# A change to a kernel

A Trainium2 kernel in raw Bass. Each change is traced through the code before it is run; then its result is given, and at the end why.

## The inputs

From the reference program:

~~~python
kernel_name = 'mk_early_fusion_d4_tok_img1024_r4_90a0c4'
~~~

The reference program's inputs, by name, type and shape:

~~~text
x: float32 [8, 256, 256, 1]
txt: float32 [8, 77, 256]
L0_tok_Wa: float32 [1024, 1]
L0_tok_ba: float32 [1]
L0_tok_Wd1: float32 [3072, 3]
L0_tok_bd1: float32 [3]
L0_tok_Wd2: float32 [12288, 3]
L0_tok_bd2: float32 [3]
L0_tok_Wd3: float32 [49152, 3]
L0_tok_bd3: float32 [3]
L0_attn_ln_g: float32 [256]
L0_attn_ln_b: float32 [256]
L0_attn_Wq: float32 [256, 256]
L0_attn_bq: float32 [256]
L0_attn_Wk: float32 [256, 256]
L0_attn_bk: float32 [256]
L0_attn_Wv: float32 [256, 256]
L0_attn_bv: float32 [256]
L0_ffn_wf: float32 [256, 256]
L0_ffn_uf: float32 [256, 256]
L0_ffn_bf: float32 [256]
L0_ffn_wi: float32 [256, 256]
L0_ffn_ui: float32 [256, 256]
L0_ffn_bi: float32 [256]
L0_ffn_wc: float32 [256, 256]
L0_ffn_uc: float32 [256, 256]
L0_ffn_bc: float32 [256]
L0_ffn_wo: float32 [256, 256]
L0_ffn_uo: float32 [256, 256]
L0_ffn_bo: float32 [256]
L0_ffn_in_c: float32 [256]
L1_attn_w_qkva: float32 [768, 256]
L1_attn_gamma: float32 [256]
L1_ffn_qweights: int32 [6, 256, 256]
L1_ffn_scales: float32 [6, 256, 16]
L1_ffn_biases: float32 [6, 256]
L1_ffn_lora_a: float32 [6, 32, 256]
L1_ffn_lora_b: float32 [6, 256, 32]
L1_ffn_ln_gamma: float32 [3, 256]
L1_ffn_ln_beta: float32 [3, 256]
L2_attn_Wq: float32 [256, 256]
L2_attn_bq: float32 [256]
L2_attn_Wk: float32 [256, 256]
L2_attn_bk: float32 [256]
L2_attn_Wv: float32 [256, 256]
L2_attn_bv: float32 [256]
L2_ffn_Wr: float32 [256, 8]
L2_ffn_br: float32 [8]
L2_ffn_W1: float32 [8, 256, 1024]
L2_ffn_W2: float32 [8, 1024, 256]
L3_attn_Wq: float32 [128, 1024]
L3_attn_Wk: float32 [128, 256]
L3_attn_Wv: float32 [128, 256]
L3_attn_Wo: float32 [1024, 256]
L3_attn_q_phase_angle: float32 [16]
L3_attn_alibi_log_slopes: float32 [16]
L3_ffn_W_sw: float32 [256, 8]
L3_ffn_b_sw: float32 [8]
L3_ffn_W1: float32 [8, 256, 1024]
L3_ffn_b1: float32 [8, 1024]
L3_ffn_W2: float32 [8, 1024, 256]
L3_ffn_b2: float32 [8, 256]
~~~

## The kernel

This version passes the check below. Parts that the changes do not touch are left out, as marked.

~~~python
from contextlib import ExitStack
import concourse.bass as bass
from concourse import mybir
F32 = mybir.dt.float32
F32R = mybir.dt.float32r
BF16 = mybir.dt.bfloat16
I32 = mybir.dt.int32
U32 = mybir.dt.uint32
ALU = mybir.AluOpType
ACT = mybir.ActivationFunctionType
AX = mybir.AxisListType
B = 8
T = 333
TT = 111
NT = 3
NTILES = B * NT
D = 256
KT = 2
IMG = 256
# ... lines 20 to 25 stand in the diff
WIDX = {n: i for i, n in enumerate(WNAMES)}
CNAMES = ["a_g", "a_b", "a_bq", "a_bk", "f_bf", "f_bi", "f_bc", "f_bo", "f_c0", "s_g", "q_g0", "q_g1",
          "q_g2", "q_b0", "q_b1", "q_b2", "q_c0", "q_c1", "q_c2", "m_bq", "m_bk"]
CIDX = {n: i for i, n in enumerate(CNAMES)}
RNAMES = ["a_bv", "m_bv", "q_0", "q_1", "q_2"]
RIDX = {n: i for i, n in enumerate(RNAMES)}
class Shared:
    def __init__(self, nc, ctx, ins):
        sb = lambda name, shape, dt=F32: ctx.enter_context(nc.sbuf_tensor(name, shape, dt))
        self.nc, self.ins = nc, ins
        self.h = sb("h", [TT, NTILES, D])
        self.mv = sb("mv", [TT, NTILES, 2])
        self.rs = sb("rs", [TT, NTILES])
        self.moments = sb("moments", [TT, NT, 6])
        self.batch_mv = sb("batch_mv", [TT, NT, 2])
        self.var_eps = sb("var_eps", [TT, NT])
        self.ident = sb("ident", [128, 128])
        self.eps = sb("eps", [128, NTILES])
        self.mhalf = sb("mhalf", [128, NTILES])
    def early(self, ctx):
        sb = lambda name, shape: ctx.enter_context(self.nc.sbuf_tensor(name, shape, F32))
        self.cols = sb("cols", [128, len(CNAMES), KT])
# ... lines 48 to 53 stand in the diff
    def col(self, name, k):
        return self.cols[:, CIDX[name], k:k + 1]
    def row(self, name):
        return self.rows[:, RIDX[name], :]
# ... lines 58 to 66 left out
def batch_stats(nc, vector, sh, b, src=None, dst=None):
    v = nc.vector
    src = sh.h if src is None else src
    dst = sh.mv if dst is None else dst
    for t in range(NT):
        v.bn_stats(sh.moments[:, t, :], src[:, NT * b + t, :])
    vector.drain()
    for t in range(NT):
        v.bn_aggr(sh.batch_mv[:, t, :], sh.moments[:, t, :])
    vector.drain()
    return v.tensor_copy(dst[:, bass.ds(NT * b, NT), :], sh.batch_mv[:, :, :])
# ... lines 78 to 85 stand in the diff
        s = sb("haar_s", [128, RB, 128])
# ... lines 87 to 191 stand in the diff
            def columns(src, r0, r1, cols):
                v.tensor_tensor(s[:, r0:r1, 0:cols // 2], src[:, r0:r1, 0:cols:2], src[:, r0:r1, 1:cols:2], ALU.add)
                v.tensor_tensor(d[:, r0:r1, 0:cols // 2], src[:, r0:r1, 0:cols:2], src[:, r0:r1, 1:cols:2], ALU.subtract)
            def analysis(src, rows, cols, approx, details):
# ... lines 196 to 235 stand in the diff
            v.tensor_reduce(zm[:, :], z3, AX.X, ALU.max)
            dve.drain()
            v.tensor_tensor(z3, z3, zm[:, :].unsqueeze(2).to_broadcast([128, 3, 3]), ALU.subtract).then_inc(z_ready, 1)
            dve.wait_ge(exp_done, 1)
# ... lines 240 to 244 left out
            v.reciprocal(ez[:, 0:1], ez[:, 0:1])
            dve.drain()
# ... lines 247 to 287 stand in the diff
    return v.tensor_scalar(sh.var_eps[:, :], sh.batch_mv[:, :, 1], EPS, None, ALU.add)
def eps_scale(nc, sh, b):
    return nc.gpsimd.tensor_tensor(sh.rs[:, bass.ds(NT * b, NT)], sh.var_eps[:, :], sh.mhalf[0:TT, 0:NT], ALU.pow)
def batch_scale(nc, pool, sh, tmp, b, kind, done=None):
    g = nc.gpsimd
    bt = bass.ds(NT * b, NT)
    var, rs = sh.mv[:, bt, 1], sh.rs[:, bt]
    a = tmp[:, 0, :]
    eps, mh = sh.eps[0:TT, 0:NT], sh.mhalf[0:TT, 0:NT]
# ... lines 297 to 303 left out
    last = g.tensor_tensor(rs, a, mh, ALU.pow)
# ... lines 305 to 307 left out
def attention16(nc, sh):
    H, DH = 16, 16
    NPAIR = 8
    NS = NPAIR * NT
    TE = T + 1
    HIGH = -4096
    AHEAD = 9
    with ExitStack() as ctx:
        sb = lambda name, shape, dt=F32: ctx.enter_context(nc.sbuf_tensor(name, shape, dt))
        pb = lambda name: ctx.enter_context(nc.psum_tensor(name, [128, 512], F32))
        pb2 = lambda name: ctx.enter_context(nc.psum_tensor(name, [128, 2, 512], F32))
        sem = lambda name: ctx.enter_context(nc.semaphore(name))
# ... lines 320 to 324 left out
        low = [sb(f"low{i}", [128, TE]) for i in range(4)]
# ... lines 326 to 331 left out
        spread = sb("spread", [128, 2, TT], F32R)
        sign = sb("sign", [128, 2])
# ... lines 334 to 336 left out
        rec = sb("rec", [TT, NT, 4])
        tmp = sb("tmp", [TT, NT, 4, DH])
        bq4 = sb("bq4", [128, KT])
        sc_tmp = sb("sc_tmp", [TT, 3, NT])
        psS = [pb2(f"psS{i}") for i in range(2)]
# ... lines 342 to 350 stand in the diff
        qt = lambda a: slice(a * TT, (a + 1) * TT)
        START = [("x", 0), ("x", 1), ("qk", 0), ("qk", 1), ("qk", 2), ("qk", 3), ("v", 0), ("v", 1), ("most", 0)]
# ... lines 353 to 356 left out
        before = lambda kind, j: (kind, j) == ("ot", 3)
        own = lambda kind, j: kind == "ot" and j < 3 or kind == "most" and j > 0
# ... lines 359 to 379 left out
        def some(n):
            return not isinstance(n, int) or n > 0
# ... lines 382 to 384 left out
        def _(sync):
            def write(b, n):
                sync.wait_ge(low_ready, 4 * b + n + 1)
                sync.dma_start(halves[n, 0], high[n][:, :]).then_inc(halves_out[n], 16)
                sync.dma_start(halves[n, 1], low[n][:, :]).then_inc(halves_out[n], 16)
# ... lines 390 to 407 left out
            sync.wait_ge(zero_cols, 1)
# ... lines 409 to 413 left out
            sync.wait_ge(sh.late_weights_in, 32)
        @block.gpsimd
        def _(pool):
# ... lines 417 to 420 left out
            r.then_inc(zero_cols, 1)
# ... lines 422 to 427 left out
            for p in range(2):
                c = g.memset(vS[p][:, :, :, DH:DH + 1], 1.0)
            c.then_inc(consts, 1)
            def lower(b, n):
# ... lines 432 to 439 stand in the diff
                batch_scale(nc, pool, sh, sc_tmp, b, "plain")
            def body(b, p, first, last):
# ... lines 442 to 447 stand in the diff
            scale(B - 1)
        @block.vector
# ... lines 450 to 455 stand in the diff
                r.then_inc(xn_ready, 1)
            def largest(b, s):
# ... lines 458 to 466 left out
            def piece(kind, j, b, p, n):
                if kind == "qk":
                    dve.wait_ge(piece_out, n + 1)
# ... lines 470 to 475 left out
                dve.wait_ge(piece_done, n + 1)
                if kind == "v":
                    for t in range(2 * j, min(2 * j + 2, NT)):
                        at = D * (t % 2)
                        r = v.tensor_tensor(vS[p][:, t, :, 0:DH], psM[0:TT, at:at + D].rearrange("p (h d) -> p h d", d=DH),
                                            sh.row("a_bv").rearrange("p (h d) -> p h d", d=DH), ALU.add)
                    r.then_inc(piece_out, 1)
                if kind == "most":
                    v.tensor_scalar(mhigh[:, :].bitcast(I32), psM[:, 0:T].bitcast(I32), HIGH, None, ALU.bitwise_and)
                    dve.drain()
                    v.scalar_tensor_tensor(mT[j % 2][:, 0:T], psM[:, 0:T], less[:, 0:1], mhigh[:, :], ALU.mult,
                                           ALU.add).then_inc(piece_out, 1)
                if kind == "ot":
# ... lines 489 to 494 left out
                    r.then_inc(piece_out, 1)
# ... lines 496 to 498 left out
                        v.tensor_tensor(hh, hh, tmp[:, t].rearrange("q h d -> q (h d)"), ALU.add)
                    if j == 3:
# ... lines 501 to 507 stand in the diff
            dve.drain()
            v.tensor_tensor(sign[:, :], sign[:, :], i4[:, 1, 0, 0:2], ALU.add)
# ... lines 510 to 519 stand in the diff
            def body(b, p, first, last):
                for s in range(NS):
                    if s == 0 and not last:
                        norm(b + 1)
                    if s + AHEAD < NS or not last:
# ... lines 525 to 530 stand in the diff
        @block.scalar
        def _(act):
            s_ = nc.scalar
            def piece(kind, j, b, p, n):
                if kind == "x":
                    act.wait_ge(piece_done, n + 1)
                    s_.activation(xT[:, j, :], psM[:, 0:T], ACT.Identity, bias=sh.col("a_b", j),
                                  scale=sh.col("a_g", j)).then_inc(piece_out, 1)
                if kind == "qk":
                    act.wait_ge(piece_done, n + 1)
                    if some(4 * b + j - 1):
                        act.wait_ge(low_ready, 4 * b + j - 1)
                    bias, scale = (bq4[:, j // 2:j // 2 + 1], DH ** -0.5) if j % 2 == 0 else (sh.col("a_bk", j // 2), 1.0)
                    s_.activation(raw[j % 2][:, :], psM[:, 0:T], ACT.Identity, bias=bias,
                                  scale=scale).then_inc(piece_out, 1)
            def exp(b, s):
                jp, a = s // NT, s % NT
                act.wait_ge(st_done, NS * b + s + 1)
                if a == 0 and some(NPAIR * b + jp - 1):
                    act.wait_ge(pv_done, NPAIR * b + jp - 1)
                s_.activation(PT[jp % 2][:, :, a, :], psT[0:TT, :, 0:T], ACT.Exp).then_inc(exp_done, 1)
# ... lines 552 to 558 stand in the diff
                for s in range(NS):
                    if s == 1 and not first:
# ... lines 561 to 570 left out
        def _(pe):
            mm = nc.tensor.matmul
            def piece(kind, j, b, p, n):
                if some(n):
                    pe.wait_ge(piece_out, n)
# ... lines 576 to 580 left out
                if kind == "qk":
                    at = 128 * (j // 2)
# ... lines 583 to 585 left out
                if kind == "v":
                    for t in range(2 * j, min(2 * j + 2, NT)):
                        at = D * (t % 2)
# ... lines 589 to 595 left out
                if kind == "ot":
                    pe.wait_ge(o_out, 4 * b + j + 1)
                    for t in range(NT):
                        r = nc.tensor.transpose(psM[0:TT, 128 * t:128 * t + 128], oS[:, qt(t)], sh.ident[:, :])
                r.then_inc(piece_done, 1)
# ... lines 601 to 611 left out
            def scores_less_most(b, p, s, first, last):
                jp, a = s // NT, s % NT
                if s % 6 == 0:
                    pe.wait_ge(piece_out, most_place(b, jp // 2, first, last) + 1)
                if some(NS * b + s):
                    pe.wait_ge(exp_done, NS * b + s)
# ... lines 618 to 624 left out
            def values(b, p, s):
                jp, a = s // NT, s % NT
                pe.wait_ge(exp_done, NS * b + s + 1)
                if s % 6 == 0 and some(4 * b + jp // 2):
                    pe.wait_ge(o_out, 4 * b + jp // 2)
                for half in range(2):
                    h = 2 * jp + half
                    at = 32 * (h % 4)
                    r = mm(psO[at:at + 32, 0:T], vS[p][:, a, h, :], PT[jp % 2][:, half, a, :], start=a == 0,
                           stop=a == NT - 1)
# ... lines 635 to 642 stand in the diff
            piece("most", 0, 0, 0, N0 - 1)
            def body(b, p, first, last):
# ... lines 645 to 659 left out
def recurrence(nc, sh, quant, fill):
    with ExitStack() as ctx:
        sb = lambda name, shape, dt=F32: ctx.enter_context(nc.sbuf_tensor(name, shape, dt))
        pb = lambda name: ctx.enter_context(nc.psum_tensor(name, [128, 512], F32))
        sem = lambda name: ctx.enter_context(nc.semaphore(name))
# ... lines 665 to 671 left out
        stats_done, begun = sem("r_stats_done"), sem("r_begun")
        ps = [pb(f"r_ps{i}") for i in range(8)]
        (xn_ready, t_done, xT_ready, gate_done, act_done, c_ready, cu_done, cu_out, y_done, y_added, y_out,
         back_done, h_added) = (sem("r_" + n) for n in (
# ... lines 676 to 681 left out
        def _(pool):
            fill.clear()
            quant.dequantise(pool)
            def body(b, p, has_next):
                pool.wait_ge(stats_done, b + 1)
                pool.sem_inc(begun, 1)
# ... lines 688 to 823 left out
        sb = lambda name, shape, dt=F32: ctx.enter_context(nc.sbuf_tensor("s_" + name, shape, dt))
        pb = lambda name: ctx.enter_context(nc.psum_tensor("s_" + name, [128, 512], F32))
        sem = lambda name: ctx.enter_context(nc.semaphore("s_" + name))
# ... lines 827 to 959 left out
class Fill:
    WIDTH = 1792
    def __init__(self, nc, ctx, targets):
        self.nc, self.targets = nc, targets
        self.zeros = ctx.enter_context(nc.sbuf_tensor("zeros", [128, self.WIDTH], F32))
# ... lines 965 to 981 left out
        R, self.ins, self.nc = 32, ins, nc
        sb = lambda name, shape, dt=F32: ctx.enter_context(nc.sbuf_tensor(name, shape, dt))
# ... lines 984 to 1008 left out
        sb = lambda name, shape, dt=F32: ctx.enter_context(nc.sbuf_tensor(name, shape, dt))
        pb = lambda name: ctx.enter_context(nc.psum_tensor(name, [128, 512], F32))
        sem = lambda name: ctx.enter_context(nc.semaphore("q_" + name))
# ... lines 1012 to 1017 left out
        mv = [sb(f"q_mv{i}", [TT, NT, 2]) for i in range(2)]
# ... lines 1019 to 1024 left out
        psZ = [pb(f"q_psZ{k}") for k in range(KT)]
# ... lines 1026 to 1225 left out
REGION = (B * T + 127) // 128 * 128
# ... lines 1227 to 1229 left out
        sb = lambda name, shape, dt=F32: ctx.enter_context(nc.sbuf_tensor("t_" + name, shape, dt))
        dram = lambda name, rows, cols: nc.dram_tensor(name, [rows, cols], F32, kind="Internal").ap()
# ... lines 1232 to 1236 left out
def masked_attention(nc, sh, ins, experts, routed):
    NP = 9
    LOWEST = -3.4028234663852886e38
    with ExitStack() as ctx:
        sb = lambda name, shape, dt=F32: ctx.enter_context(nc.sbuf_tensor("m_" + name, shape, dt))
        pb = lambda name: ctx.enter_context(nc.psum_tensor("m_" + name, [128, 512], F32))
        sem = lambda name: ctx.enter_context(nc.semaphore("m_" + name))
# ... lines 1244 to 1252 left out
        mx, nm, su, rec = (sb(n, [TT, 2]) for n in ("mx", "nm", "su", "rec"))
# ... lines 1254 to 1258 left out
        L, oh, w, before = (sb(n, [TT, NT, E]) for n in ("L", "oh", "w", "before"))
# ... lines 1260 to 1283 left out
        FIRST = [("x", 0), ("x", 1), ("q", 0), ("q", 1), ("k", 0), ("k", 1)]
        EVERY = [("x", 0), ("x", 1), ("q", 0), ("rx", 0), ("q", 1), ("rx", 1), ("k", 0), ("k", 1)]
        FIRST_V = [("v", 0), ("v", 1), ("v", 2)]
        EVERY_V = [("rl", 0), ("v", 0), ("v", 1), ("v", 2), ("rk", 0)]
        some = lambda n: not isinstance(n, int) or n > 0
# ... lines 1289 to 1679 left out
class Experts:
    SIZE = KT * 1024 + 8 * D
    def __init__(self, nc, ctx):
        end = 229344
        self.at = end - 4 * E * self.SIZE
# ... lines 1685 to 1689 left out
def top1_experts(nc, sh, experts, routed):
    FF = 1024
    with ExitStack() as c2:
        sem = lambda name: c2.enter_context(nc.semaphore("t_" + name))
        sb = lambda name, shape, dt=F32: c2.enter_context(nc.sbuf_tensor("t_" + name, shape, dt))
        pb = lambda name: c2.enter_context(nc.psum_tensor("t_" + name, [128, 512], F32))
# ... lines 1696 to 1701 left out
        mom, mv = sb("mom", [128, 6]), [sb(f"mv{i}", [128, 2]) for i in range(2)]
        ve, rs = ([sb(f"{n}{i}", [128, 1]) for i in range(2)] for n in ("ve", "rs"))
# ... lines 1704 to 1706 left out
        psG = [pb(f"psG{i}") for i in range(2)]
# ... lines 1708 to 1879 left out
def alibi_attention(nc, sh, ins, routed, stream, xs, out):
# ... lines 1881 to 1885 left out
    with ExitStack() as ctx:
        sb = lambda name, shape, dt=F32: ctx.enter_context(nc.sbuf_tensor("l_" + name, shape, dt))
        pb = lambda name: ctx.enter_context(nc.psum_tensor("l_" + name, [128, 512], F32))
        sem = lambda name: ctx.enter_context(nc.semaphore("l_" + name))
# ... lines 1890 to 1903 left out
        Sm = sb("S", [TT, 2, 2 * T])
# ... lines 1905 to 1920 left out
        L, oh, w, before = (sb(n, [TT, NT, E]) for n in ("L", "oh", "w", "before"))
# ... lines 1922 to 1927 left out
        psA, psB, psP = (ctx.enter_context(nc.psum_tensor(f"l_{n}", [128, 2, 512], F32)) for n in ("psA", "psB", "psP"))
# ... lines 1929 to 1938 left out
        x_in, h_in = sem("x_in"), sem("h_in")
# ... lines 1940 to 1949 left out
        at = lambda t: TT * (t * (t + 1) // 2)
# ... lines 1951 to 1970 left out
        def some(n):
            return not isinstance(n, int) or n > 0
# ... lines 1973 to 2414 left out
GELU_IN = 1.4142135623730951 / 1.41421
# ... lines 2416 to 2422 left out
        part = slice(0, KT * 1024) if layer == 0 else slice(KT * 1024, Experts.SIZE)
# ... lines 2424 to 2429 left out
def capacity_experts(nc, sh, ins, stream, xs, out):
    assert CAP == T
    with ExitStack() as ctx:
        with ExitStack() as c2:
# ... lines 2434 to 2516 left out
            def _(act):
                s = nc.scalar
                act.wait_ge(b1_ready, 1)
                def body(e, p, i, has_next):
                    for f in range(NF):
                        act.wait_ge(h_done, NF * e + f + 1)
                        s.activation(hT[p][:, f, :], psH[f % 4][:, 0:T], ACT.Gelu, bias=b1[:, e, f:f + 1],
                                     scale=GELU_IN).then_inc(g_ready, 1)
                experts2(act, body)
            @block.tensor
            def _(pe):
# ... lines 2528 to 2536 left out
                def first(e, p, i):
                    pe.wait_ge(stream.w_in[p][0], 16 * (i + 1))
                    pe.wait_ge(xT_ready, e + 1)
                    for f in range(NF):
# ... lines 2541 to 2544 left out
                        r.then_inc(h_done, 1)
                turn(0, 0, 0)
                first(0, 0, 0)
                def body(e, p, i, has_next):
# ... lines 2549 to 2553 left out
                    for t in range(NT):
                        pe.wait_ge(y_out, NT * e + (t - 1 if t >= 2 else 0))
                        for f in range(NF):
                            at = KT * 1024 + D * f
# ... lines 2558 to 2561 left out
def clear_semaphores(nc):
# ... lines 2563 to 2569 left out
    with nc.Block() as block:
        @block.sync
        def _(sync):
            for a, b in runs:
# ... lines 2574 to 2580 stand in the diff
        routed = Routed(nc, ctx)
        with ExitStack() as early:
            sh.early(early)
            with ExitStack() as most:
# ... lines 2585 to 2588 left out
                fill = Fill(nc, most, [xs2[0:FILL2, :], routed.xs])
# ... lines 2590 to 2598 left out
def layout(inp):
    import numpy as np
    a = {k: np.asarray(v) for k, v in inp.items()}
# ... lines 2602 to 2610 stand in the diff
        w["f_" + n] = a["L0_ffn_" + n].T
    w["s_q"], w["s_kv"], w["s_a"] = (a["L1_attn_w_qkva"][i * D:(i + 1) * D].T for i in range(3))
# ... lines 2613 to 2657 left out
~~~

## The check

Each version is built for the chip and then run in the instruction-level simulator with its race detector on. The run must end, and the outputs must be finite and agree with the reference within bounds. A version can fail by a data race, a semaphore race, a deadlock, NaN or inf, wrong values, a read of memory that it has not written, or a refusal by the build. The simulator fills memory that was never written with NaN and refuses most reads of bytes that still belong to an earlier tile.

## Change 1, to the kernel above

~~~diff
--- before.py
+++ after.py
@@ -20,6 +20,7 @@
 TXT = 77
 EPS = 1e-5
 E = 8
+WD_COLS = 30 * 48 + 2 * 64
 WNAMES = ["a_q", "a_k", "a_v", "f_wf", "f_uf", "f_wi", "f_ui", "f_wc", "f_uc", "f_wo", "f_uo",
           "s_q", "s_kv", "s_a", "m_q", "m_k", "m_v"]
 NW = len(WNAMES) - 3
@@ -48,6 +49,7 @@
         self.rows = sb("rows", [TT, len(RNAMES), D])
         self.w_last = sb("w_last", [128, 3, KT, D])
         self.weights_in = ctx.enter_context(self.nc.semaphore("weights_in"))
+        self.h_rest = ctx.enter_context(self.nc.semaphore("h_rest"))
         self.late_weights_in = ctx.enter_context(self.nc.semaphore("late_weights_in"))
     def most(self, ctx):
         self.w = ctx.enter_context(self.nc.sbuf_tensor("w", [128, NW, KT, D], F32))
@@ -78,8 +80,12 @@
 def tokenise(nc, sh, ins, h0):
     RB = 16
     n1, n2, n3 = 8 * 128, 4 * 64, 2 * 32
+    G1, G2, G3 = 3 * n1 // 128, 3 * n2 // 128, 4 * n3 // 128
+    NG = (G1 + G2 + G3) // 4
+    NTURN = 6
     with ExitStack() as ctx:
         sb = lambda name, shape, dt=F32: ctx.enter_context(nc.sbuf_tensor(name, shape, dt))
+        pb = lambda name: ctx.enter_context(nc.psum_tensor(name, [128, 512], F32))
         sem = lambda name: ctx.enter_context(nc.semaphore(name))
         img = sb("img", [128, RB, IMG])
         out = sb("img_out", [128, RB, IMG])
@@ -87,105 +93,156 @@
         d = sb("haar_d", [128, RB, 128])
         a1 = sb("a1", [128, 8, 128])
         a2 = sb("a2", [128, 4, 64])
-        a3 = sb("a3", [128, 2, 32])
-        det = [sb("det1", [128, 3, n1]), sb("det2", [128, 3, n2]), sb("det3", [128, 3, n3])]
-        wd = [sb("wd1", [128, 3, 3 * n1]), sb("wd2", [128, 3, 3 * n2]), sb("wd3", [128, 3, 3 * n3])]
-        wa = sb("wa", [128, n3])
+        det1 = sb("det1", [128, 3, n1])
+        det2 = sb("det2", [128, 3, n2])
+        low3 = sb("low_band", [128, 4, n3])
+        a3 = low3[:, 0, :].rearrange("p (r c) -> p r c", r=2)
+        det = [det1[:, :, :], det2[:, :, :], low3[:, 1:4, :]]
+        e1 = [sb("e11", [128, n1]), sb("e12", [128, n2])]
+        e2 = [sb("e21", [128, n1]), sb("e22", [128, n2])]
+        hi1, hi2 = sb("hi1", [128, RB, 128]), sb("hi2", [128, 8, 64])
+        wd = sb("wd", [128, WD_COLS])
+        turned = sb("det_turned", [128, NG, 512])
         gb = sb("gb", [128, 10])
         gs = sb("gs", [128, 10])
         group = sb("group", [128, 128])
+        own = sb("own_row", [128, 16])
+        prod = sb("prod", [128, 10, 16])
         dots = sb("dots", [128, 10])
         z = sb("z", [128, 10])
         zm = sb("zm", [128, 3])
         ez = sb("ez", [128, 10])
-        ps = ctx.enter_context(nc.psum_tensor("ps_gate", [128, 512], F32))
-        var2 = sb("var2", [TT, NT])
-        wa_in, txt_in, h_done = (sem(n) for n in ("wa_in", "txt_in", "h_done"))
-        img_in = [sem(f"img_in{i}") for i in range(2)]
-        h0_out, h_in = ([sem(f"{n}{b}") for b in range(B)] for n in ("h0_out", "h_in"))
-        wd_in = [[sem(f"wd_in{lv}{j}") for j in range(3 if lv == 0 else 1)] for lv in range(3)]
-        dots_done, summed, z_ready, exp_done, image_ready, group_ready = (
-            sem(n) for n in ("dots_done", "summed", "z_ready", "exp_done", "image_ready", "group_ready"))
-        const_ready = sem("const_ready")
+        psG = [pb(f"ps_turn{i}") for i in range(NTURN)]
+        psD = pb("ps_dots")
+        psZ = pb("ps_gate")
+        (wd_in, gb_in, txt_in, h_done, dots_done, dots_ready, summed, z_ready, exp_done, ez_ready, image_ready,
+         group_ready, ident_ready, mhalf_ready, det_ready, turn_done, turn_out, e_ready, hi_ready, h0_first,
+         h_first) = (sem(n) for n in (
+             "wd_in", "gb_in", "txt_in", "h_done", "dots_done", "dots_ready", "summed", "z_ready", "exp_done",
+             "ez_ready", "image_ready", "group_ready", "ident_ready", "mhalf_ready", "det_ready", "turn_done",
+             "turn_out", "e_ready", "hi_ready", "h0_first", "h_first"))
+        img_in = [sem(f"img_in{i}") for i in range(4)]
+        h0_half, h0_rest = sem("h0_half"), sem("h0_rest")
         block = ctx.enter_context(nc.Block())
+        def det_of(g):
+            c = 4 * g
+            return 1 + c // 8 if c < G1 else 4 if c + 4 <= G1 + G2 else 5
+        def chunk(c):
+            if c < G1:
+                return det1[:, :, :].rearrange("p j n -> p (j n)")[:, 128 * c:128 * c + 128]
+            if c < G1 + G2:
+                c -= G1
+                return det2[:, :, :].rearrange("p j n -> p (j n)")[:, 128 * c:128 * c + 128]
+            c -= G1 + G2
+            return low3[:, :, :].rearrange("p j n -> p (j n)")[:, 128 * c:128 * c + 128]
+        def weights(c):
+            if c < G1:
+                return 112, 48, wd[:, 48 * c:48 * c + 48], c == 0, c == G1 - 1
+            if c < G1 + G2:
+                return 64, 48, wd[:, 48 * c:48 * c + 48], c == G1, c == G1 + G2 - 1
+            at = 48 * (G1 + G2) + 64 * (c - G1 - G2)
+            return 0, 64, wd[:, at:at + 64], c == G1 + G2, c == G1 + G2 + G3 - 1
         @block.sync
         def _(sync):
             rows = ins["x"].rearrange("(p r) c -> p r c", r=RB)
-            for half in range(2):
-                sync.dma_start(img[:, 8 * half:8 * half + 8, :], rows[:, 8 * half:8 * half + 8, :]).then_inc(img_in[half], 16)
-            for lv in (2, 1, 0):
-                for j, arrived in enumerate(wd_in[lv]):
-                    part = slice(j, j + 1) if lv == 0 else slice(0, 3)
-                    for b in range(B):
-                        sync.dma_start(wd[lv][16 * b:16 * b + 16, part, :], ins[f"wd{lv}"][:, part, :]).then_inc(arrived, 16)
-            for half in range(2):
-                sync.wait_ge(image_ready, half + 1)
-                for b in range(B):
-                    sync.dma_start(h0[b, 0:IMG, :].rearrange("(p r) c -> p r c", r=RB)[:, 8 * half:8 * half + 8, :],
-                                   out[16 * b:16 * b + 16, 8 * half:8 * half + 8, :]).then_inc(h0_out[b], 16)
-            for b in range(B):
-                sync.wait_ge(h0_out[b], 32)
-                sync.dma_start(sh.h[:, NT * b:NT * b + 2, :],
-                               h0[b, 0:2 * TT, :].rearrange("(t p) c -> p t c", p=TT)).then_inc(h_in[b], 16)
+            for i in range(4):
+                sync.dma_start(img[:, 4 * i:4 * i + 4, :], rows[:, 4 * i:4 * i + 4, :]).then_inc(img_in[i], 16)
+            h0_rows = h0.rearrange("(p r) c -> p r c", r=RB)
+            sync.wait_ge(image_ready, 1)
+            sync.dma_start(h0_rows[:, 0:8, :], out[:, 0:8, :]).then_inc(h0_half, 16)
+            sync.wait_ge(image_ready, 2)
+            sync.dma_start(h0_rows[0:16, 8:16, :], out[0:16, 8:16, :]).then_inc(h0_first, 16)
+            sync.dma_start(h0_rows[16:128, 8:16, :], out[16:128, 8:16, :]).then_inc(h0_rest, 16)
+            sync.wait_ge(h0_half, 16)
+            sync.wait_ge(h0_first, 16)
+            sync.dma_start(sh.h[:, 0:2, :], h0[0:2 * TT, :].rearrange("(t p) c -> p t c", p=TT)).then_inc(h_first, 16)
+            sync.wait_ge(h0_rest, 16)
+            later = h0[IMG:B * IMG, :].rearrange("(b q) c -> q b c", q=IMG)
+            for t in range(2):
+                sync.dma_start(sh.h[:, NT + t:NTILES:NT, :], later[t * TT:(t + 1) * TT]).then_inc(sh.h_rest, 16)
             sync.wait_ge(sh.weights_in, 48)
         @block.gpsimd
         def _(pool):
-            nc.gpsimd.memset(sh.ident[:, :], 0.0)
-            nc.gpsimd.memset(group[:, :], 1.0)
-            nc.gpsimd.memset(sh.eps[:, :], EPS)
-            nc.gpsimd.memset(sh.mhalf[:, :], -0.5)
+            g = nc.gpsimd
+            g.memset(sh.ident[:, :], 0.0)
+            g.memset(group[:, :], 1.0)
+            g.memset(sh.eps[:, :], EPS)
+            g.memset(sh.mhalf[:, :], -0.5).then_inc(mhalf_ready, 1)
             pool.drain()
-            nc.gpsimd.affine_select(out=sh.ident[:, :], in_=sh.ident[:, :], compare_op=ALU.not_equal, fill=1.0,
-                                    base=0, pattern=[[-1, 128]], channel_multiplier=1)
+            g.affine_select(out=sh.ident[:, :], in_=sh.ident[:, :], compare_op=ALU.not_equal, fill=1.0,
+                            base=0, pattern=[[-1, 128]], channel_multiplier=1).then_inc(ident_ready, 1)
             g3 = group[:, :].rearrange("p (g r) -> p g r", r=16)
-            nc.gpsimd.affine_select(out=g3, in_=g3, compare_op=ALU.is_ge, fill=0.0,
-                                    base=0, pattern=[[-16, 8], [0, 16]], channel_multiplier=1)
+            g.affine_select(out=g3, in_=g3, compare_op=ALU.is_ge, fill=0.0,
+                            base=0, pattern=[[-16, 8], [0, 16]], channel_multiplier=1)
             pool.drain()
-            nc.gpsimd.affine_select(out=g3, in_=g3, compare_op=ALU.is_ge, fill=0.0,
-                                    base=15, pattern=[[16, 8], [0, 16]],
-                                    channel_multiplier=-1).then_inc(group_ready, 1)
-            g = nc.gpsimd
-            eps, mh = sh.eps[0:TT, 0:NT], sh.mhalf[0:TT, 0:NT]
-            for b in range(B):
-                pool.wait_ge(h_done, b + 1)
-                var, r = sh.mv[:, NT * b:NT * b + NT, 1], sh.rs[:, NT * b:NT * b + NT]
-                g.tensor_tensor(var2[:, :], var, eps, ALU.add)
-                pool.drain()
-                g.tensor_tensor(r, var2[:, :], mh, ALU.pow)
-                pool.drain()
-                g.tensor_tensor(var2[:, :], r, r, ALU.mult)
-                pool.drain()
-                g.tensor_tensor(var2[:, :], var2[:, :], var, ALU.mult)
-                pool.drain()
-                g.tensor_tensor(var2[:, :], var2[:, :], eps, ALU.add)
-                pool.drain()
-                g.tensor_tensor(var2[:, :], var2[:, :], mh, ALU.pow)
-                pool.drain()
-                g.tensor_tensor(r, r, var2[:, :], ALU.mult)
-                pool.drain()
+            g.affine_select(out=g3, in_=g3, compare_op=ALU.is_ge, fill=0.0,
+                            base=15, pattern=[[16, 8], [0, 16]],
+                            channel_multiplier=-1).then_inc(group_ready, 1)
+            for n in range(3):
+                cols, r0, r1 = ((64, 0, 4), (128, 0, 4), (128, 4, 8))[n]
+                lv = 1 if n == 0 else 0
+                part = slice(r0 * cols, r1 * cols)
+                hi = (hi2 if lv else hi1)[:, 2 * r0:2 * r1, :]
+                a, b = (e[lv][:, part].rearrange("p (r c) -> p r c", c=cols) for e in (e1, e2))
+                pool.wait_ge(e_ready, n + 1)
+                g.tensor_tensor(hi[:, 0:8:2, :], a, b, ALU.add)
+                g.tensor_tensor(hi[:, 1:8:2, :], a, b, ALU.subtract).then_inc(hi_ready, 1)
+            pool.wait_ge(h_done, 1)
+            g.tensor_tensor(sh.rs[:, 0:NT], sh.rs[:, 0:NT], sh.mhalf[0:TT, 0:NT], ALU.pow)
         @block.scalar
         def _(act):
-            act.dma_start(wa[:, :], ins["wa"]).then_inc(wa_in, 16)
-            act.dma_start(gb[:, :], ins["gb"].partition_broadcast(128)).then_inc(wa_in, 16)
+            act.dma_start(gb[:, :], ins["gb"].partition_broadcast(128)).then_inc(gb_in, 16)
+            act.dma_start(wd[:, :], ins["wd"]).then_inc(wd_in, 16)
             act.dma_start(sh.cols[:, :, :], ins["cols"]).then_inc(sh.weights_in, 16)
+            for i in range(4):
+                act.wait_ge(img_in[i], 16)
             act.dma_start(sh.h[IMG - 2 * TT:TT, 2:NTILES:NT, :], ins["txt"].rearrange("b q c -> q b c")).then_inc(txt_in, 16)
-            for arrived in wd_in[0]:
-                act.wait_ge(arrived, 16 * B)
             act.dma_start(sh.w[:, 0:3, :, :], ins["w"][:, 0:3, :, :]).then_inc(sh.weights_in, 16)
             act.dma_start(sh.rows[:, :, :], ins["rows"].partition_broadcast(TT)).then_inc(sh.weights_in, 16)
+            act.dma_start(sh.w[:, 3:, :, :], ins["w"][:, 3:NW, :, :]).then_inc(sh.late_weights_in, 16)
+            act.dma_start(sh.w_last[:, :, :, :], ins["w"][:, NW:, :, :]).then_inc(sh.late_weights_in, 16)
+            for g in range(NG):
+                act.wait_ge(turn_done, g + 1)
+                nc.scalar.activation(turned[:, g, :], psG[g % NTURN][:, :], ACT.Copy).then_inc(turn_out, 1)
             act.wait_ge(z_ready, 1)
             nc.scalar.activation(ez[:, 0:1], z[:, 0:1], ACT.Exp, scale=-1.0)
             nc.scalar.activation(ez[:, 1:10], z[:, 1:10], ACT.Exp).then_inc(exp_done, 1)
-            for b in range(B):
-                act.wait_ge(h0_out[b], 32)
-                act.dma_start(sh.h[0:IMG - 2 * TT, NT * b + 2, :], h0[b, 2 * TT:IMG, :]).then_inc(h_in[b], 16)
-            act.dma_start(sh.w[:, 3:, :, :], ins["w"][:, 3:NW, :, :]).then_inc(sh.late_weights_in, 16)
-            act.dma_start(sh.w_last[:, :, :, :], ins["w"][:, NW:, :, :]).then_inc(sh.late_weights_in, 16)
+            act.wait_ge(ez_ready, 1)
+            for lv, part in ((1, slice(0, n2)), (0, slice(0, n1 // 2)), (0, slice(n1 // 2, n1))):
+                w = 4 if lv else 7
+                nc.scalar.activation(e1[lv][:, part], det[lv][:, 1, part], ACT.Copy, scale=ez[:, w + 1:w + 2])
+                nc.scalar.activation(e2[lv][:, part], det[lv][:, 2, part], ACT.Copy,
+                                     scale=ez[:, w + 2:w + 3]).then_inc(e_ready, 1)
+            act.wait_ge(h0_half, 16)
+            act.wait_ge(h0_first, 16)
+            act.dma_start(sh.h[0:IMG - 2 * TT, 2, :], h0[2 * TT:IMG, :]).then_inc(h_first, 16)
+            act.wait_ge(h0_rest, 16)
+            act.dma_start(sh.h[0:IMG - 2 * TT, NT + 2:NTILES:NT, :],
+                          h0[IMG:B * IMG, :].rearrange("(b q) c -> q b c", q=IMG)[2 * TT:IMG]).then_inc(sh.h_rest, 16)
         @block.tensor
         def _(pe):
+            def dot(g):
+                pe.wait_ge(turn_out, g + 1)
+                for i in range(4):
+                    at, n, w, first, last = weights(4 * g + i)
+                    r = nc.tensor.matmul(psD[:, at:at + n], turned[:, g, 128 * i:128 * i + 128], w, start=first,
+                                         stop=last, skip_group_check=True)
+                return r
+            pe.wait_ge(ident_ready, 1)
+            pe.wait_ge(wd_in, 16)
+            for g in range(NG):
+                pe.wait_ge(det_ready, det_of(g))
+                if g >= NTURN:
+                    pe.wait_ge(turn_out, g - NTURN + 1)
+                for i in range(4):
+                    r = nc.tensor.transpose(psG[g % NTURN][:, 128 * i:128 * i + 128], chunk(4 * g + i), sh.ident[:, :])
+                r.then_inc(turn_done, 1)
+                if g > 0:
+                    dot(g - 1)
+            dot(NG - 1).then_inc(dots_done, 1)
             pe.wait_ge(group_ready, 1)
-            pe.wait_ge(dots_done, 1)
-            nc.tensor.matmul(ps[:, 0:10], group[:, :], dots[:, :], start=True, stop=True).then_inc(summed, 1)
+            pe.wait_ge(dots_ready, 1)
+            nc.tensor.matmul(psZ[:, 0:10], group[:, :], dots[:, :], start=True, stop=True).then_inc(summed, 1)
         @block.vector
         def _(dve):
             v = nc.vector
@@ -196,40 +253,37 @@
                 s_ = s[:, 0:rows, 0:cols // 2]
                 d_ = d[:, 0:rows, 0:cols // 2]
                 if src is img:
-                    for half in range(2):
-                        dve.wait_ge(img_in[half], 16)
-                        columns(img, 8 * half, 8 * half + 8, cols)
+                    for i in range(4):
+                        dve.wait_ge(img_in[i], 16)
+                        columns(img, 4 * i, 4 * i + 4, cols)
                 else:
                     columns(src, 0, rows, cols)
                 dve.drain()
-                dt = details[:, :, :].rearrange("p j (r c) -> p j r c", c=cols // 2)
-                v.tensor_tensor(approx, s_[:, 0:rows:2, :], s_[:, 1:rows:2, :], ALU.add)
-                v.tensor_tensor(dt[:, 0], s_[:, 0:rows:2, :], s_[:, 1:rows:2, :], ALU.subtract)
-                v.tensor_tensor(dt[:, 1], d_[:, 0:rows:2, :], d_[:, 1:rows:2, :], ALU.add)
-                v.tensor_tensor(dt[:, 2], d_[:, 0:rows:2, :], d_[:, 1:rows:2, :], ALU.subtract)
-                dve.drain()
-            analysis(img, 16, 256, a1[:, :, :], det[0])
-            analysis(a1, 8, 128, a2[:, :, :], det[1])
-            analysis(a2, 4, 64, a3[:, :, :], det[2])
+                dt = details.rearrange("p j (r c) -> p j r c", c=cols // 2)
+                r = [v.tensor_tensor(dt[:, 0], s_[:, 0:rows:2, :], s_[:, 1:rows:2, :], ALU.subtract),
+                     v.tensor_tensor(dt[:, 1], d_[:, 0:rows:2, :], d_[:, 1:rows:2, :], ALU.add),
+                     v.tensor_tensor(dt[:, 2], d_[:, 0:rows:2, :], d_[:, 1:rows:2, :], ALU.subtract)]
+                last = v.tensor_tensor(approx, s_[:, 0:rows:2, :], s_[:, 1:rows:2, :], ALU.add)
+                dve.drain()
+                return r, last
+            dve.wait_ge(ident_ready, 1)
+            v.tensor_reduce(own[:, :], sh.ident[:, :].rearrange("p (b q) -> p q b", b=B), AX.X, ALU.add)
             for c, lv in enumerate((2, 1, 0)):
                 v.memset(gs[:, 1 + 3 * c:4 + 3 * c], 2.0 ** -(lv + 1))
             v.memset(gs[:, 0:1], 2.0 ** -3)
-            dve.wait_ge(wa_in, 32)
-            junk = out[:, :, :].rearrange("p r c -> p (r c)")
-            v.tensor_tensor_reduce(junk[:, 0:n3], a3[:, :, :].rearrange("p r c -> p (r c)"), wa[:, :], 1.0, 0.0,
-                                   ALU.mult, ALU.add, dots[:, 0:1])
-            for c, (lv, n) in enumerate(((2, n3), (1, n2), (0, n1))):
-                for j in range(3):
-                    if j < len(wd_in[lv]):
-                        dve.wait_ge(wd_in[lv][j], 16 * B)
-                    dve.drain()
-                    r = v.tensor_tensor_reduce(junk[:, 0:3 * n], det[lv][:, :, :].rearrange("p j n -> p (j n)"),
-                                               wd[lv][:, j, :], 1.0, 0.0, ALU.mult, ALU.add,
-                                               dots[:, 1 + 3 * c + j:2 + 3 * c + j])
-            r.then_inc(dots_done, 1)
+            for r in analysis(img, 16, 256, a1[:, :, :], det[0])[0]:
+                r.then_inc(det_ready, 1)
+            analysis(a1, 8, 128, a2[:, :, :], det[1])[0][2].then_inc(det_ready, 1)
+            analysis(a2, 4, 64, a3, det[2])[1].then_inc(det_ready, 1)
+            dve.wait_ge(dots_done, 1)
+            v.tensor_tensor(prod[:, :, :], psD[:, 0:160].rearrange("p (o q) -> p o q", q=16),
+                            own[:, :].unsqueeze(1).to_broadcast([128, 10, 16]), ALU.mult)
+            dve.drain()
+            v.tensor_reduce(dots[:, :], prod[:, :, :], AX.X, ALU.add).then_inc(dots_ready, 1)
             dve.wait_ge(summed, 1)
-            v.tensor_tensor(z[:, :], ps[:, 0:10], gs[:, :], ALU.mult)
+            v.tensor_tensor(z[:, :], psZ[:, 0:10], gs[:, :], ALU.mult)
             dve.drain()
+            dve.wait_ge(gb_in, 16)
             v.tensor_tensor(z[:, :], z[:, :], gb[:, :], ALU.add)
             dve.drain()
             z3 = z[:, 1:10].rearrange("p (l j) -> p l j", j=3)
@@ -247,41 +301,50 @@
             v.tensor_tensor(e3, e3, zm[:, :].unsqueeze(2).to_broadcast([128, 3, 3]), ALU.mult)
             dve.drain()
             for a, b, f in ((0, 4, 2.0 ** -6), (4, 7, 2.0 ** -4), (7, 10, 2.0 ** -2)):
-                v.tensor_scalar(ez[:, a:b], ez[:, a:b], f, None, ALU.mult)
+                r = v.tensor_scalar(ez[:, a:b], ez[:, a:b], f, None, ALU.mult)
+            r.then_inc(ez_ready, 1)
             dve.drain()
             v.tensor_scalar(z[:, :], ez[:, :], -1.0, None, ALU.mult)
+            v.tensor_scalar(a3, a3, ez[:, 0:1], None, ALU.mult)
             dve.drain()
-            v.tensor_scalar(a3[:, :, :], a3[:, :, :], ez[:, 0:1], None, ALU.mult)
-            dve.drain()
-            def synthesis(rec, details, g, r0, r1, cols, dst):
-                dt = details[:, :, :].rearrange("p j (r c) -> p j r c", c=cols)
+            def synthesis(rec, details, g, r0, r1, cols, dst, n=None):
+                dt = details.rearrange("p j (r c) -> p j r c", c=cols)
                 dt = [dt[:, j, r0:r1, :] for j in range(3)]
                 rec, dst = rec[:, r0:r1, :], dst[:, 2 * r0:2 * r1, :]
                 lo = s[:, 2 * r0:2 * r1, 0:cols]
-                hi = d[:, 2 * r0:2 * r1, 0:cols]
-                n = 2 * (r1 - r0)
+                hi = (d if n is None else hi1 if n else hi2)[:, 2 * r0:2 * r1, 0:cols]
                 w = lambda j: ez[:, g + j:g + j + 1]
                 nw = lambda j: z[:, g + j:g + j + 1]
-                v.scalar_tensor_tensor(lo[:, 0:n:2, :], dt[0], w(0), rec, ALU.mult, ALU.add)
-                v.scalar_tensor_tensor(lo[:, 1:n:2, :], dt[0], nw(0), rec, ALU.mult, ALU.add)
-                v.tensor_scalar(dt[1], dt[1], w(1), None, ALU.mult)
-                dve.drain()
-                v.scalar_tensor_tensor(hi[:, 0:n:2, :], dt[2], w(2), dt[1], ALU.mult, ALU.add)
-                v.scalar_tensor_tensor(hi[:, 1:n:2, :], dt[2], nw(2), dt[1], ALU.mult, ALU.add)
+                rows = 2 * (r1 - r0)
+                v.scalar_tensor_tensor(lo[:, 0:rows:2, :], dt[0], w(0), rec, ALU.mult, ALU.add)
+                v.scalar_tensor_tensor(lo[:, 1:rows:2, :], dt[0], nw(0), rec, ALU.mult, ALU.add)
+                if n is None:
+                    v.tensor_scalar(dt[1], dt[1], w(1), None, ALU.mult)
+                    dve.drain()
+                    v.scalar_tensor_tensor(hi[:, 0:rows:2, :], dt[2], w(2), dt[1], ALU.mult, ALU.add)
+                    v.scalar_tensor_tensor(hi[:, 1:rows:2, :], dt[2], nw(2), dt[1], ALU.mult, ALU.add)
+                else:
+                    dve.wait_ge(hi_ready, n + 1)
                 dve.drain()
                 v.tensor_tensor(dst[:, :, 0:2 * cols:2], lo, hi, ALU.add)
-                r = v.tensor_tensor(dst[:, :, 1:2 * cols:2], lo, hi, ALU.subtract)
-                return r
-            synthesis(a3[:, :, :], det[2], 1, 0, 2, 32, a2)
+                return v.tensor_tensor(dst[:, :, 1:2 * cols:2], lo, hi, ALU.subtract)
+            synthesis(a3, det[2], 1, 0, 2, 32, a2)
             dve.drain()
-            synthesis(a2[:, :, :], det[1], 4, 0, 4, 64, a1)
+            synthesis(a2[:, :, :], det[1], 4, 0, 4, 64, a1, 0)
             dve.drain()
             for half in range(2):
-                synthesis(a1[:, :, :], det[0], 7, 4 * half, 4 * half + 4, 128, out).then_inc(image_ready, 1)
+                synthesis(a1[:, :, :], det[0], 7, 4 * half, 4 * half + 4, 128, out, 1 + half).then_inc(image_ready, 1)
             dve.wait_ge(txt_in, 16)
-            for b in range(B):
-                dve.wait_ge(h_in[b], 32)
-                batch_stats(nc, dve, sh, b).then_inc(h_done, 1)
+            dve.wait_ge(h_first, 32)
+            dve.wait_ge(mhalf_ready, 1)
+            entry_stats(nc, dve, sh, 0).then_inc(h_done, 1)
+def entry_stats(nc, vector, sh, b):
+    batch_stats(nc, vector, sh, b)
+    return nc.vector.tensor_scalar(sh.rs[:, NT * b:NT * b + NT], sh.batch_mv[:, :, 1], 1.0 + EPS, EPS * EPS, ALU.mult,
+                                   ALU.add)
+def entry_scale(nc, sh, b):
+    rs = sh.rs[:, NT * b:NT * b + NT]
+    return nc.gpsimd.tensor_tensor(rs, rs, sh.mhalf[0:TT, 0:NT], ALU.pow)
 def stats_and_eps(nc, vector, sh, b):
     v = nc.vector
     batch_stats(nc, vector, sh, b)
@@ -342,9 +405,10 @@
         psT = pb2("psT")
         psO, psM = pb("psO"), pb("psM")
         (consts, xn_ready, high_ready, low_ready, s_done, mx_ready, max_done, st_done, exp_done, pv_done, o_out,
-         piece_done, piece_out, begun, zero_cols, stats_done) = (sem(n) for n in (
+         piece_done, piece_out, begun, zero_cols, stats_done, bq_ready, entered, entry_scaled) = (sem(n) for n in (
              "consts", "xn_ready", "high_ready", "low_ready", "s_done", "mx_ready", "max_done", "st_done",
-             "exp_done", "pv_done", "o_out", "piece_done", "piece_out", "begun", "zero_cols", "stats_done"))
+             "exp_done", "pv_done", "o_out", "piece_done", "piece_out", "begun", "zero_cols", "stats_done", "bq_ready",
+             "entered", "entry_scaled"))
         halves_out = [sem(f"halves_out{n}") for n in range(4)]
         stack_in = [sem(f"stack_in{n}") for n in range(4)]
         block = ctx.enter_context(nc.Block())
@@ -432,8 +496,12 @@
                 pool.wait_ge(high_ready, 4 * b + n + 1)
                 pool.sem_inc(begun, 1)
                 g.tensor_tensor(low[n][:, 0:T], raw[n % 2][:, :], high[n][:, 0:T], ALU.subtract).then_inc(low_ready, 1)
+            def entry(b):
+                pool.wait_ge(entered, b)
+                entry_scale(nc, sh, b).then_inc(entry_scaled, 1)
             for n in range(4):
                 lower(0, n)
+            entry(1)
             def scale(b):
                 pool.wait_ge(stats_done, b + 1)
                 pool.sem_inc(begun, 1)
@@ -442,6 +510,9 @@
                 for n in range(4):
                     if not last:
                         lower(b + 1, n)
+                if first:
+                    for n in range(2, B):
+                        entry(n)
                 if not first:
                     scale(b - 1)
             batches(pool, body)
@@ -450,6 +521,8 @@
         def _(dve):
             v = nc.vector
             def norm(b):
+                if some(b):
+                    dve.wait_ge(entry_scaled, b)
                 for t in range(NT):
                     r = v.tensor_scalar(xn[:, t, :], sh.h[:, 3 * b + t, :], sh.mv[:, 3 * b + t, 0:1],
                                         sh.rs[:, bass.ds(3 * b + t, 1)], ALU.subtract, ALU.mult)
@@ -501,7 +574,7 @@
                         dve.drain()
                         batch_stats(nc, dve, sh, b).then_inc(stats_done, 1)
             norm(0)
-            v.tensor_scalar(bq4[:, :], sh.cols[:, CIDX["a_bq"], :], DH ** -0.5, None, ALU.mult).then_inc(consts, 1)
+            v.tensor_scalar(bq4[:, :], sh.cols[:, CIDX["a_bq"], :], DH ** -0.5, None, ALU.mult).then_inc(bq_ready, 1)
             i4 = sh.ident[:, :].rearrange("p (s u c) -> p s u c", s=2, u=2)
             v.tensor_tensor(sign[:, :], i4[:, 0, 0, 0:2], i4[:, 0, 1, 0:2], ALU.subtract)
             v.tensor_reduce(less[:, :], i4[:, :, 1, :], AX.XY, ALU.add, negate=True)
@@ -510,10 +583,12 @@
             dve.drain()
             v.tensor_tensor(sign[:, :], sign[:, :], i4[:, 1, 1, 0:2], ALU.subtract)
             dve.drain()
-            v.tensor_copy(spread[:, :, :], sign[:, :].unsqueeze(2).to_broadcast([128, 2, TT])).then_inc(consts, 1)
-            dve.wait_ge(consts, 3)
+            v.tensor_copy(spread[:, :, :], sign[:, :].unsqueeze(2).to_broadcast([128, 2, TT]))
+            dve.wait_ge(consts, 1)
             for n, (kind, j) in enumerate(START[:-1]):
                 piece(kind, j, 0, 0, n)
+            dve.wait_ge(sh.h_rest, 48)
+            entry_stats(nc, dve, sh, 1).then_inc(entered, 1)
             for s in range(AHEAD):
                 largest(0, s)
             piece("most", 0, 0, 0, N0 - 1)
@@ -525,6 +600,8 @@
                         largest(*of(b, p, s + AHEAD)[::2])
                     for args in pieces(b, p, s, first, last):
                         piece(*args)
+                    if first and s % 4 == 2:
+                        entry_stats(nc, dve, sh, 2 + s // 4).then_inc(entered, 1)
                 if last:
                     piece(*tail())
             batches(dve, body)
@@ -552,7 +629,7 @@
             def out(b, g):
                 act.wait_ge(pv_done, NPAIR * b + 2 * g + 2)
                 s_.activation(oS[:, :], psO[:, 0:T], ACT.Copy).then_inc(o_out, 1)
-            act.wait_ge(consts, 3)
+            act.wait_ge(bq_ready, 1)
             for n, (kind, j) in enumerate(START):
                 piece(kind, j, 0, 0, n)
             def body(b, p, first, last):
@@ -635,8 +712,6 @@
                 if a == NT - 1:
                     r.then_inc(pv_done, 1)
             for n, (kind, j) in enumerate(START[:-1]):
-                if n == 0:
-                    pe.wait_ge(consts, 3)
                 piece(kind, j, 0, 0, n)
             for s in range(AHEAD):
                 scores(0, 0, s)
@@ -2574,7 +2649,7 @@
                 sync.sem_clear(range(a, b))
 def program(nc, ins, out):
     with ExitStack() as ctx:
-        h0 = nc.dram_tensor("h0_scratch", [B, T, D], F32, kind="Internal").ap()
+        h0 = nc.dram_tensor("h0_scratch", [B * IMG, D], F32, kind="Internal").ap()
         xs2 = nc.dram_tensor("xs2_scratch", [FILL2 + B * T, ROW], F32, kind="Internal").ap()
         sh = Shared(nc, ctx, ins)
         experts = Experts(nc, ctx)
@@ -2602,9 +2677,12 @@
     o = {}
     o["x"] = a["x"].reshape(B * IMG, IMG)
     o["txt"] = a["txt"]
-    for lv, name, n in ((0, "L0_tok_Wd3", 8 * 128), (1, "L0_tok_Wd2", 4 * 64), (2, "L0_tok_Wd1", 2 * 32)):
-        o[f"wd{lv}"] = a[name].reshape(3, 16, n, 3).transpose(1, 3, 0, 2).reshape(16, 3, 3 * n)
-    o["wa"] = np.tile(a["L0_tok_Wa"].reshape(16, 64), (8, 1))
+    parts = [a[name].reshape(3, 16, n // 128, 128, 3).transpose(3, 0, 2, 4, 1).reshape(128, -1)
+             for name, n in (("L0_tok_Wd3", 8 * 128), ("L0_tok_Wd2", 4 * 64))]
+    low = np.zeros((4 * 64, 4, 16), np.float32)
+    low[0:64, 0] = a["L0_tok_Wa"].reshape(16, 64).T
+    low[64:, 1:] = a["L0_tok_Wd1"].reshape(3, 16, 64, 3).transpose(0, 2, 3, 1).reshape(3 * 64, 3, 16)
+    o["wd"] = np.concatenate(parts + [low.reshape(2, 128, 64).transpose(1, 0, 2).reshape(128, -1)], 1)
     o["gb"] = np.concatenate([a["L0_tok_ba"], a["L0_tok_bd1"], a["L0_tok_bd2"], a["L0_tok_bd3"]])
     w = {"a_q": a["L0_attn_Wq"], "a_k": a["L0_attn_Wk"], "a_v": a["L0_attn_Wv"]}
     for n in ("wf", "uf", "wi", "ui", "wc", "uc", "wo", "uo"):
~~~

### Trace

1. Hunks in order.
- `WD_COLS`; semaphore `sh.h_rest`.
- `tokenise` buffers: `low3`, `e1`, `e2`, `hi1`, `hi2`, `wd`, `turned`, `own`, `prod`; PSUM `psG` (6), `psD`, `psZ`; new semaphores.
- Sync: four image loads, split `h0` stores, strided loads of `sh.h`. Pool: `hi` sums and one `rs` power. ACT: PSUM copies, `e1`/`e2`, DMAs. PE: transposes and dot matmuls. DVE: reordered analysis, `prod`/`dots`, split synthesis, `entry_stats`.
- `attention16`: `bq_ready`, `entered`, `entry_scaled`; Pool `entry`; `norm` wait; `consts` 3 becomes 1; ACT and PE lose `consts` waits.
- `h0` shape [2048, 256]; host layout of `wd`.

2. Space. Before, the wavelet weights took 47.25 KiB and `wa` 0.25. Now `wd` is 1568 × 4 = 6272 bytes, `turned` 16 KiB, `e1`+`e2` 10 KiB, `hi1`+`hi2` 10 KiB, `prod` 640 bytes, and `low3` replaces `a3` and `det3` at equal size. The net falls by about 4.5 KiB. PSUM is 6 + 1 + 1 = 8 banks, and `attention16` itself opens 4 + 2 + 2 = 8, so no outer bank is held there. Tokenise semaphores drop from 33 to 27.

3. Could a transpose read an unfinished detail? G1=24, G2=6, G3=2, NG=8. `det_of`: g=0,1 give 1; g=2,3 give 2; g=4,5 give 3; g=6 (c=24..27, 28 ≤ 30) gives 4; g=7 (c=28..31) gives 5. Increments come from `dt[:,0]`, `dt[:,1]`, `dt[:,2]` of level 0, then level 1's `dt[:,2]`, then level 2's `approx`, issued last. VectorE is strict FIFO by the Trainium skill's architecture of queues (page "TensorE: Matmul & The Clock Gate"), so each count covers the earlier writes. g=7 reads det2 chunks 4,5 and both `low3` chunks, all behind count 5.

4. `psG` reuse: g=6 writes slot 0 after `turn_out` ≥ 1, g=7 slot 1 after 2. `dot(g)` waits `turn_out` g+1, and `turned[:, g]` is never reused. No cycle: ACT copy g needs only `turn_done` g+1.

5. Do three accumulation groups in `psD` damage each other? The Trainium skill (page "PSUM — Partial Sum Buffer") says that a start clears the bits of the whole bank, not the data. Groups run c=0..23 at columns 112..159, c=24..29 at 64..111, c=30,31 at 0..63. Each is finished before the next start, so cleared bits hurt nobody. DVE reads after `dots_done`, attached to the last matmul.

6. Values of the dots. Output column o·16+q: Wa o=0, Wd1 o=1..3, Wd2 4..6, Wd3 7..9, the old `dots` order. Host: (d,q,nc,k,o) transposed (3,0,2,4,1) gives k, then chunk d·(n/128)+nc, then o, q; this matches the flattened `det`. `low` rows 0..63 hold Wa and row 64+64d+n holds Wd1, matching `low3`; offset 48·30 + 64c is right. `own[p,q]` sums ident over b, hence 1 where p mod 16 = q. `prod` reduced over q selects the proper weight row.

7. Synthesis. ACT waits `ez_ready`, set on the last `ez` scaling. Level 1: w=4, scales `ez[5]`, `ez[6]`; level 0: w=7, scales 8, 9. Pool n=0 fills `hi2[:,0:8]`, n=1 `hi1[:,0:8]`, n=2 `hi1[:,8:16]`, from parts 0:256, 0:512, 512:1024 after `e_ready` 1, 2, 3. DVE waits `hi_ready` 1, 2, 3 with the same rows. Sum and difference equal the former two multiply-adds. Does DVE overwrite a detail ACT reads? The in-place `dt[1]` scaling runs only for `n is None`, which is `det[2]`; ACT reads `det[0]` and `det[1]`. `a3` is scaled after `dots_done`, so PE has read it. GpSimd touches only SBUF here.

8. DRAM path. `h0` row 256b+16r' maps to partition 16b+r'. Batch 0 is partitions 0..15: `h0_half` plus `h0_first`. Both Sync and ACT wait both before loading tiles 0,1 and `h[0:34, 2]`. The later loads also wait `h0_rest`. Slices 3:24:3, 4:24:3, 5:24:3 each have 7 tiles, equal to b=1..7 of `later`. Text fills partitions 34..110, 77 rows. `h_first` totals 32 and `h_rest` 16·3=48; each waited at its full total, so no partial count can satisfy it.

9. Loads under `h_rest` may still be in flight when the tokenise block ends. Source is DRAM `h0`, destination `sh.h`, neither freed, and the semaphore lives in `early`. Batch 0's norm reads tiles 0..2 only. DVE waits `sh.h_rest` 48 before `entry_stats(1)`, and every later batch is read by DVE after that.

10. The folded scale: the old product was ((v+e)(v/(v+e)+e))^-1/2 = (v+ev+e²)^-1/2. New `rs` = v(1+EPS)+EPS², then power -0.5. Equal. `batch_mv` is drained before it is read, and the next `bn_aggr` comes after another drain.

11. Entry protocol. `entered` becomes 1 before `largest`, then 2..7 at s=2,6,...,22 of the first body. Pool does `lower(0,0..3)`, `entry(1)`, then `lower(1,·)`, `entry(2..7)`. Norm(1) at s=0 waits `entry_scaled` 1, needing finished START pieces, the `sh.h_rest` loads and `entry_stats(1)`, which DVE issues before it. Norm(2), in the next body, waits 2; Pool's `lower(1,·)` is fed by batch 1's pieces inside the first body, none of which needs entry 2. No cycle. `scale(0)` follows on Pool after `stats_done` 1, behind DVE's norm(0), so `rs` is not overwritten early. Last trip: norm(7) waits 7, the final count. The `mv` copy precedes the `entered` increment on DVE.

12. Removed `consts` waits. Who orders `spread` and the ones column for PE? DVE writes `spread`, waits `consts` 1, then does ("v",0), incrementing `piece_out`. PE's ("v",1) piece waits `piece_out` 7, which includes it. Scores and values come later. ACT needs `bq4`, covered by `bq_ready`; its early writes are `xT` and `raw`. Pool initialisations in left-out lines 422 to 427 are not judged; the printed one touches `vS`, which ACT does not write.

13. Does Pool's final power, with no drain now, reach norm(0)? It lies before the Block end, and DVE reads it in the next Block. The Trainium skill does not say what Block exit does; the old DVE stream also ended a Block with no drain. This is a small residual risk.

14. Weighing: no fault followed to failure. The riskiest new access is the DVE read of `sh.h` for batches 1..7 in the next block, closed by `dve.wait_ge(sh.h_rest, 48)`; next is `spread` read by PE, closed by the `piece_out` chain. Remaining doubt sits in unseen initialisations and the Block edge. The forecast is a pass.

Verdict before the run: it passes the check (chance of passing: 83 in 100).

### Result

The version passed the check. It also gave the right result on a Trainium2 chip.

## Why change 1 passed

A near version failed with a data race:

~~~text
RaceCondition: Single-core race (core 0)
WRITE(haar_d) without proper synchronization with prior op READ(haar_d) which is DVE instruction #52, but this WRITE is only synchronized with DVE instructions through #43.
Prior Instruction I-306 : DVE TensorTensor out=[dt.float32@a2_set+1:[[256, 128], [2, 128]]] in=[dt.float32@haar_s_set:[[2048, 128], [128, 4], [1, 32]], dt.float32@haar_d_set:[[2048, 128], [128, 4], [1, 32]]] op=AluOpType.subtract 
Current Instruction I-86 :  PL TensorTensor wait:S[e_ready]>=2 out=[dt.float32@haar_d_set:[[2048, 128], [256, 4], [1, 128]]] in=[dt.float32@e11_set:[[1024, 128], [1, 512]], dt.float32@e21_set:[[1024, 128], [1, 512]]] op=AluOpType.add 
~~~

From that version to this one:

~~~diff
--- before.py
+++ after.py
@@ -101,4 +101,5 @@
         e1 = [sb("e11", [128, n1]), sb("e12", [128, n2])]
         e2 = [sb("e21", [128, n1]), sb("e22", [128, n2])]
+        hi1, hi2 = sb("hi1", [128, RB, 128]), sb("hi2", [128, 8, 64])
         wd = sb("wd", [128, WD_COLS])
         turned = sb("det_turned", [128, NG, 512])
@@ -182,5 +183,5 @@
                 lv = 1 if n == 0 else 0
                 part = slice(r0 * cols, r1 * cols)
-                hi = d[:, 2 * r0:2 * r1, 0:cols] if lv == 0 else d[:, 8:16, 64:128]
+                hi = (hi2 if lv else hi1)[:, 2 * r0:2 * r1, :]
                 a, b = (e[lv][:, part].rearrange("p (r c) -> p r c", c=cols) for e in (e1, e2))
                 pool.wait_ge(e_ready, n + 1)
@@ -312,5 +313,5 @@
                 rec, dst = rec[:, r0:r1, :], dst[:, 2 * r0:2 * r1, :]
                 lo = s[:, 2 * r0:2 * r1, 0:cols]
-                hi = d[:, 8:16, 64:128] if n == 0 else d[:, 2 * r0:2 * r1, 0:cols]
+                hi = (d if n is None else hi1 if n else hi2)[:, 2 * r0:2 * r1, 0:cols]
                 w = lambda j: ez[:, g + j:g + j + 1]
                 nw = lambda j: z[:, g + j:g + j + 1]
~~~

The delicate place is the early start of the Pool sums. ACT begins the products after `ez_ready`, and Pool needs only `e_ready`, so its `hi` writes run beside DVE's level-3 synthesis, which still uses `d`.

The near version wrote `d[:, 2 * r0:2 * r1, 0:cols]` for level 0. The message names both sides. I-86 (`wait:S[e_ready]>=2`) writes `haar_d` rows 0, 2, 4, 6, columns 0 to 127. I-306, DVE #52, reads rows 0 to 3, columns 0 to 31, to form `a2`. Rows 0 and 2 overlap, and Pool was ordered only behind DVE #43, likely the scaling that carries `ez_ready`. `hi_ready` makes DVE wait for Pool; nothing made Pool wait for DVE's level-3 reads of `d`, which come after #43.

By the code, the n=2 sums would also have covered `d[:, 8:16, 64:128]`, the level-2 high band; the message does not name that pair.

Here `hi1` and `hi2` are separate tensors. Pool writes each region once, DVE reads it only after `hi_ready` 1, 2 or 3, and `d` is chosen only for `n is None`, so Pool never touches it.

The rule, from message and code: a wait orders only what precedes the increments it follows.

The trace in hindsight. The forecast was right. Step 7 carries the case: it matches `hi2` and the two halves of `hi1` to `hi_ready` 1, 2, 3 and limits the in-place path to `n is None`. It asks whether DVE spoils ACT's details but never whether Pool's output meets DVE's reads of `d`, the near version's fault; step 14 ranks other accesses as riskiest.

Step 2 is false at "falls by about 4.5 KiB": 48652 bytes go (48384 + 256 + 12 for `var2`) and 43840 come with `own`, a fall of 4812 bytes, 4.7 KiB.

Step 12 left the initialisations in lines not printed, and step 13 left the Block edge open; the simulator pass settles both for the checker, and the chip gave the right result in its run.

To carry over. When work moves to another engine that starts on an early semaphore, check whether its output buffer is still read by the engine that used it before; a wait in the consumer protects the new data, not the old reads.
